# A change to a kernel

A Trainium2 kernel in raw Bass for eight cores. Each change is traced through the code before it is run; then its result is given, and at the end why.

## The inputs

From the reference program:

~~~python
kernel_name = 'mk_recurrent_d1_jaxref_1024_739be9'
~~~

The reference program's inputs, by name, type and shape, before any split over the cores:

~~~text
L0_attn_x: float32 [16, 4096, 1024]
L0_attn_time_decay: float32 [1024]
L0_attn_time_first: float32 [1024]
L0_attn_time_mix_k: float32 [1, 1, 1024]
L0_attn_time_mix_v: float32 [1, 1, 1024]
L0_attn_time_mix_r: float32 [1, 1, 1024]
L0_attn_Wk: float32 [1024, 1024]
L0_attn_Wv: float32 [1024, 1024]
L0_attn_Wr: float32 [1024, 1024]
L0_attn_Wo: float32 [1024, 1024]
L0_ffn_W_fc: float32 [4096, 1024]
L0_ffn_b_fc: float32 [4096]
L0_ffn_A_fc: float32 [16, 1024]
L0_ffn_B_fc: float32 [4096, 16]
L0_ffn_W_proj: float32 [1024, 4096]
L0_ffn_b_proj: float32 [1024]
L0_ffn_A_proj: float32 [16, 4096]
L0_ffn_B_proj: float32 [1024, 16]
~~~

## The kernel

This version passes the check below. Parts that the changes do not touch are left out, as marked.

~~~python
import numpy as np
import ml_dtypes
import concourse.bass as bass
import concourse.mybir as mybir
from concourse.bass_utils import run_bass_kernel_spmd
from contextlib import ExitStack
F32 = mybir.dt.float32
BF16 = mybir.dt.bfloat16
AF = mybir.ActivationFunctionType
ALU = mybir.AluOpType
AX = mybir.AxisListType
BF = ml_dtypes.bfloat16
C = 1024
CB = 8
FF = 4096
FB = 32
R = 16
TC = 512
NCH = 16
NCORE = 8
ROWS = 2 * 4096
XW = TC + 2
NSLAB = 56
RING = 8
MAGIC = 12582912.0
CAP = float(2 ** 40)
A_LEN = 50
def use_mid(i):
    return A_LEN * i + (8 if i == 0 else 0)
def use_r(i, db):
    return A_LEN * i + db + (0 if i == 0 else 1)
def use_fc(i, fb):
    return A_LEN * i + 9 + fb
def use_mid2(i):
    return A_LEN * i + 41
def use_pj(i, g):
    return A_LEN * i + 42 + g
def slab_r(i, db):
    return NSLAB * i + db
def slab_fc(i, fb):
    return NSLAB * i + 8 + 6 * (fb // 4) + fb % 4 + (2 if i == 0 else 0)
def slab_k(i, db):
    return NSLAB * i + 8 + 6 * db + (0 if i == 0 else 4)
def slab_v(i, db):
    return slab_k(i, db) + 1
def is_cast(n):
    if n < NSLAB:
        return n < 8 or (n - 8) % 6 < 2
    return n < NSLAB + 8 or (n < 2 * NSLAB and (n - NSLAB - 8) % 6 >= 4)
def is_rounded(n):
    return n < NSLAB and not is_cast(n)
def is_kept(n):
    return is_rounded(n) or (n >= NSLAB and is_cast(n))
def landed(n):
    return 16 * sum(1 for m in range(n % RING, n + 1, RING)
                    if is_cast(m) == is_cast(n) and not is_rounded(m))
def kept(n):
    return 16 * sum(1 for m in range(n % RING, n, RING) if is_kept(m))
FC_REST = [fb for fb in range(FB) if fb % 4]
FC_AT = [24 + fb // 4 if fb % 4 == 0 else FC_REST.index(fb) for fb in range(FB)]
PJ_AT = [16, 17, 18, 19] + list(range(16)) + list(range(20, 32))
def build_nc():
    nc = bass.Bass("TRN2", target_bir_lowering=False,
                   dynamic_dma_scratch_size=2048)
    def din(name, shape, dt=F32):
        return nc.dram_tensor(name, shape, dt, kind="ExternalInput").ap()
    xd = din("xd", [ROWS, C])
    y = nc.dram_tensor("y", [ROWS, C], F32, kind="ExternalOutput").ap()
# ... lines 69 to 77 left out
    def scratch(name, shape):
        return nc.dram_tensor(name, shape, BF16, kind="Internal").ap()
    wk_s = scratch("wk_s", [C, C]); wv_s = scratch("wv_s", [C, C])
    wr_s = scratch("wr_s", [C, C]); wfc_s = scratch("wfc_s", [FF, C])
    with ExitStack() as ctx:
        def sb(name, shape, dt=F32):
            return ctx.enter_context(nc.sbuf_tensor(name, shape, dt))
# ... lines 85 to 88 left out
        with nc.sbuf_tensor("first", [128, 2048], F32) as staged:
# ... lines 90 to 119 left out
        with nc.sbuf_tensor("stg", [128, 32 * 1024], F32) as staged:
# ... lines 121 to 129 left out
        def place(n, count=1):
            return stg[:, n * 1024:(n + count) * 1024]
# ... lines 132 to 136 left out
        PA = ctx.enter_context(nc.psum_tensor("PA", [128, 2048], F32))
        PK = ctx.enter_context(nc.psum_tensor("PK", [128, 1024], F32))
        PV = ctx.enter_context(nc.psum_tensor("PV", [128, 1024], F32))
        def sem(name):
            return ctx.enter_context(nc.semaphore("sem_" + name))
        pe_small = sem("pe_small"); pe_T = sem("pe_T")
        pe_mid = sem("pe_mid"); pe_w = sem("pe_w"); pe_fc = sem("pe_fc")
        pe_mid2 = sem("pe_mid2"); pe_pj = sem("pe_pj"); pe_o = sem("pe_o")
        a_A = sem("a_A"); a_T = sem("a_T"); a_ew = sem("a_ew"); a_q = sem("a_q"); a_fq = sem("a_fq")
        a_lv = sem("a_lv"); a_rs = sem("a_rs")
        a_a = sem("a_a"); a_b = sem("a_b"); a_e = sem("a_e")
        a_ln = sem("a_ln"); a_rd = sem("a_rd")
        v_const = sem("v_const"); v_vw = sem("v_vw")
        v_pm = sem("v_pm"); v_pmx = sem("v_pmx"); v_am = sem("v_am"); v_sc = sem("v_sc")
        v_scale = sem("v_scale"); v_inv = sem("v_inv"); v_qd = sem("v_qd")
        v_fq = sem("v_fq"); v_tr = sem("v_tr"); v_q1 = sem("v_q1"); v_bs = sem("v_bs")
# ... lines 153 to 172 left out
        N_SMALL = 5
        ALONE = (3, 7, 11, 15)
        MOVED = {41: 1, 42: -1}
        def bank_a(n):
            if n >= A_LEN:
                n += MOVED.get(n % A_LEN, 0)
            return PA[:, (n % 4) * 512:(n % 4 + 1) * 512]
        def bank_k(db):
            return PK[:, (db % 2) * 512:(db % 2 + 1) * 512]
        def bank_v(db):
            return PV[:, (db % 2) * 512:(db % 2 + 1) * 512]
        def bank_t(tb):
            return bank_k(tb).bitcast(BF16)
        def slot(n):
            return ring[:, (n % RING) * 1024:(n % RING + 1) * 1024]
# ... lines 188 to 193 left out
        with nc.Block() as block:
            @block.tensor
            def _(e):
                def open_a(n):
                    if n >= A_LEN and n % A_LEN in (41, 42, 45):
                        e.wait_ge(a_A, n - 3 + {41: 1, 42: -1, 45: 1}[n % A_LEN])
                    elif n >= 4:
                        e.wait_ge(a_A, n - 3)
                    return bank_a(n)
                def slab(n):
                    if is_rounded(n):
                        e.wait_ge(v_fq, 4 * ((n - 8) // 6) + (n - 8) % 6 - 1)
                    else:
                        e.wait_ge((q_cs if is_cast(n) else q_sl)[n % RING], landed(n))
                    return slot(n)
                def turn(c, tb):
                    e.wait_ge(v_xn, 4 * c + tb + 1)
                    if tb >= 2:
                        e.wait_ge(a_T, 4 * c + tb - 1)
                    elif c > 0:
                        e.wait_ge(v_e1, 8 * (c - 1) + 7 + tb)
                    for cb in range(CB):
                        t = e.transpose(bank_t(tb)[:, cb * 128:(cb + 1) * 128],
                                        xnn[:, tb * 1024 + cb * 128:
                                            tb * 1024 + (cb + 1) * 128], s_eyeb[:, :])
                    t.then_inc(pe_T, 1)
                def product(dst, w, rhs, width, off, done):
                    for cb in range(CB):
                        o = cb * width + off
                        t = e.matmul(dst, w[:, cb * 128:(cb + 1) * 128],
                                     rhs[:, o:o + 512], start=(cb == 0), stop=(cb == 7))
                    t.then_inc(done, 1)
                def middle(i):
                    p = open_a(use_mid(i))
                    for cb in range(CB):
                        if i > 0 and cb == 0:
                            e.wait_ge(a_T, 4 * (i + 1))
                        o = cb * XW + 2
                        t = e.matmul(p, afc[:, cb * 128:(cb + 1) * 128],
                                     xn_ct[:, o:o + 512], start=(cb == 0), stop=(cb == 7))
                    t.then_inc(pe_mid, 1)
                def receive(i):
                    e.wait_ge(v_mr, 8 * (i + 1))
                    for db in range(8):
                        p = open_a(use_r(i, db))
                        product(p, slab(slab_r(i, db)), xr, 512, 0, pe_w)
                def key_value(i, db):
                    if db == 0:
                        e.wait_ge(v_mv, 8 * (i + 1))
                    if i == 0 and db == 1:
                        e.wait_ge(v_scale, 1)
                    if db >= 2 or i > 0:
                        e.wait_ge(v_e1, 8 * i + db - 1)
                    product(bank_k(db), slab(slab_k(i, db)), xk, 512, 0, pe_w)
                    if db >= 2:
                        e.wait_ge(v_bv, 8 * i + db - 1)
                    elif i > 0:
                        e.wait_ge(v_sg, 8 * (i - 1) + 7 + db)
                    product(bank_v(db), slab(slab_v(i, db)), xv, 512, 0, pe_w)
                def expand(i, db):
                    for fb in range(4 * db, 4 * db + 4):
                        p = open_a(use_fc(i, fb))
                        w = slab(slab_fc(i, fb))
                        for cb in range(CB):
                            o = cb * XW + 2
                            t = e.matmul(p, w[:, cb * 128:(cb + 1) * 128],
                                         xn_ct[:, o:o + 512], start=(cb == 0), stop=False)
                        t.then_inc(pe_w, 1)
                    if db == 0:
                        e.wait_ge(a_A, use_mid(i) + 1)
                    for j in range(4):
                        t = e.matmul(bank_a(use_fc(i, 4 * db + j)),
                                     bfc[32 * j:32 * j + 32, db * 128:(db + 1) * 128],
                                     mid[32 * j:32 * j + 32, :], start=False, stop=True,
                                     tile_position=(32 * j, 0))
                    t.then_inc(pe_fc, 1)
                def project(i, g):
                    tb, half = g // 2, g % 2
                    p = open_a(use_pj(i, g))
                    for fb in range(FB):
                        if g == 0 and fb >= 28:
                            e.wait_ge(a_A, use_fc(i, fb) + 1)
                        o = fb * 1024 + half * 512
                        e.matmul(p, h[:, fb * 512 + tb * 128:fb * 512 + (tb + 1) * 128],
                                 wpj[:, o:o + 512], start=(fb == 0), stop=False)
                def project_end(i, g):
                    tb, half = g // 2, g % 2
                    if g == 0:
                        e.wait_ge(a_A, use_mid2(i) + 1)
                        if i == 0:
                            e.wait_ge(q_hml, 16 * 3)
                    e.matmul(bank_a(use_pj(i, g)), mid2[:, tb * 128:(tb + 1) * 128],
                             bpj[:, half * 512:(half + 1) * 512],
                             start=False, stop=True).then_inc(pe_pj, 1)
                def project_first():
                    for g in range(3):
                        open_a(use_pj(0, g))
                    for fb in range(FB):
                        if fb % 2 == 0:
                            e.wait_ge(v_qd, fb // 2 + 1)
                        for g in range(3):
                            tb, half = g // 2, g % 2
                            o = fb * 1024 + half * 512
                            e.matmul(bank_a(use_pj(0, g)),
                                     h[:, fb * 512 + tb * 128:fb * 512 + (tb + 1) * 128],
                                     wpj[:, o:o + 512], start=(fb == 0), stop=False)
                def magnitude(m):
                    if m == 1:
                        e.wait_ge(v_e1, 8)
                        e.wait_ge(v_bv, 8)
                    e.wait_ge(v_pmx, m + 1)
                    e.transpose(PK[0:1, 512:640], am[:, 0:1], s_eyef[:, :]
                                ).then_inc(pe_small, 1)
                    e.wait_ge(v_am, m + 1)
                    e.matmul(PV[:, 512:513], s_ones[:, :], am[0:1, 1:2],
                             start=True, stop=True).then_inc(pe_small, 1)
                def middle2(i):
                    p = open_a(use_mid2(i))
                    if i == 0:
                        e.wait_ge(a_A, use_fc(i, FB - 1) + 1)
                    for fb in range(FB):
                        j = fb % 4
                        t = e.matmul(p[32 * j:32 * j + 32, :], apj[:, fb * 32:(fb + 1) * 32],
                                     h[:, fb * 512:(fb + 1) * 512],
                                     start=(fb < 4), stop=(fb >= FB - 4),
                                     tile_position=(0, 32 * j))
                    t.then_inc(pe_mid2, 1)
                def output(i, g):
                    tb, half = g // 2, g % 2
                    if g == 0:
                        if i == 0:
                            e.wait_ge(q_wo, 16 * 8)
                        e.wait_ge(v_rw, 8 * (i + 1))
                    else:
                        if g >= 2:
                            e.wait_ge(v_sg, 8 * i + g - 1)
                    for cb in range(CB):
                        o = cb * 512 + tb * 128
                        wo_at = cb * 1024 + half * 512
                        t = e.matmul(bank_v(g), sr[:, o:o + 128], wo[:, wo_at:wo_at + 512],
                                     start=(cb == 0), stop=(cb == 7))
                    t.then_inc(pe_o, 1)
                e.wait_ge(q_small, 16 * N_SMALL)
                for tb in range(4):
                    turn(0, tb)
                receive(0)
                e.wait_ge(q_a, 16 * 10)
                middle(0)
                key_value(0, 0)
                magnitude(0)
                expand(0, 0)
                for db in range(1, 8):
                    key_value(0, db)
                    expand(0, db)
                middle2(0)
                for tb in range(4):
                    turn(1, tb)
                magnitude(1)
                project_first()
                for g in range(3):
                    project_end(0, g)
                project(0, 3)
                for g in range(3):
                    output(0, g)
                project_end(0, 3)
                output(0, 3)
                for g in range(4, 8):
                    project(0, g)
                    project_end(0, g)
                    output(0, g)
                for i in range(1, NCH):
                    middle(i)
                    receive(i)
                    for db in range(8):
                        expand(i, db)
                        key_value(i, db)
                    project(i, 0)
                    if i + 1 < NCH:
                        turn(i + 1, 0)
# ... lines 373 to 387 left out
            def _(e):
                def tokens(c, tb):
                    if c == 0 and tb >= 2:
                        return first[:, (tb - 2) * 1024:(tb - 1) * 1024]
                    return xld[:, tb % 2 * 1024:(tb % 2 + 1) * 1024]
                def stats(c, tb):
                    m = 4 * c + tb
                    s = tb % 2
                    e.wait_ge(q_x[s], 16 * (m // 2 + 1))
                    if c > 0:
                        e.wait_ge(v_ag, m - 3)
                    for half in range(2):
                        e.bn_stats(st[:, tb * 12 + half * 6:tb * 12 + half * 6 + 6],
                                   tokens(c, tb)[:, half * 512:half * 512 + 512]
                                   ).then_inc(v_st, 1)
                    if c > 0:
                        e.wait_ge(v_xn, m - 3)
                        e.wait_ge(a_lv, 2 * c - 2 + tb // 2 + 1)
                    e.wait_ge(v_st, 2 * m + 2)
                    e.bn_aggr(mv[:, 2 * tb:2 * tb + 2], st[:, tb * 12:tb * 12 + 12]
                              ).then_inc(v_ag, 1)
                def normalise(c, tb):
                    m = 4 * c + tb
                    e.wait_ge(a_rs, 2 * c + tb // 2 + 1)
                    e.wait_ge(v_ag, m + 1)
                    if c == 1:
                        e.wait_ge(v_fq, 6)
                    elif c > 1:
                        e.wait_ge(pe_T, m - 3)
                    e.tensor_scalar(xnn[:, tb * 1024:(tb + 1) * 1024],
                                    tokens(c, tb),
                                    mv[:, 2 * tb:2 * tb + 1], rs[:, tb:tb + 1],
                                    ALU.subtract, ALU.mult).then_inc(v_xn, 1)
                def previous(c):
                    if c % 8 == 0:
                        e.memset(xn3[:, :, 1:2], 0.0).then_inc(v_pv, 1)
                    else:
                        e.wait_ge(v_mv, 8 * c)
                        e.tensor_copy(xn3[:, :, 1:2], xn3[:, :, 513:514]
                                      ).then_inc(v_pv, 1)
                def mix(c, cb):
# ... lines 429 to 432 left out
                    if cb == 0:
                        e.wait_ge(a_T, 4 * (c + 1))
                        e.wait_ge(v_pv, c + 1)
                        if c > 0:
# ... lines 437 to 502 left out
                def wkv_tail(i, db):
                    k = 8 * i + db
                    e.wait_ge(a_rd, k + 1)
                    e.wait_ge(v_num, k + 1)
                    e.tensor_tensor(num[:, :], num[:, :], den[:, :], ALU.mult
                                    ).then_inc(v_t1, 1)
                    e.wait_ge(v_t1, k + 1)
                    e.wait_ge(a_A, use_r(i, db) + 1)
                    e.tensor_tensor(sr[:, db * 512:(db + 1) * 512], num[:, :],
                                    sr[:, db * 512:(db + 1) * 512], ALU.mult
                                    ).then_inc(v_rw, 1)
                def final(i, g):
                    n = 8 * i + g
                    s, gs = n % 3, g % 2
                    gate = gt[:, gs * 512:(gs + 1) * 512]
                    rest = xres[:, s * 512:(s + 1) * 512]
                    e.wait_ge(a_A, use_pj(i, g) + 1)
                    e.wait_ge(pe_o, n + 1)
                    e.tensor_tensor(gate, gate, bank_v(g), ALU.mult).then_inc(v_sg, 1)
                    e.wait_ge(v_sg, n + 1)
                    e.wait_ge(q_xr[s], 16 * (n // 3 + 1))
                    e.tensor_tensor(rest, rest, gate, ALU.add).then_inc(v_y, 1)
# ... lines 525 to 534 left out
                def largest(s, at, count):
                    e.tensor_reduce(pm[:, s:s + 1], place(at, count), AX.X, ALU.max,
                                    apply_absolute_value=True).then_inc(v_pm, 1)
                def largest_fc(s):
                    e.wait_ge(q_stg[s], 16)
                    largest(s, 4 * s, 4)
                def largest_proj(s):
                    e.wait_ge(q_pj[s - 1], 16)
                    if s == 1:
                        largest(13 + s, 4, 2)
                    else:
                        largest(13 + s, 3 * s, 3)
                def largest_transit(t):
                    e.wait_ge(q_tr, 16 * (t + 1))
                    e.tensor_reduce(pm[:, 8 + t:9 + t], transit, AX.X, ALU.max,
                                    apply_absolute_value=True).then_inc(v_tr, 1)
                def scale(m):
                    if m == 0:
                        e.wait_ge(v_pm, 8)
                        e.tensor_reduce(am[:, 0:1], pm[:, 0:8], AX.X, ALU.max
                                        ).then_inc(v_pmx, 1)
                    else:
                        e.wait_ge(v_pm, 15)
                        e.wait_ge(v_tr, 6)
                        e.wait_ge(pe_small, 2)
                        e.tensor_reduce(am[:, 0:1], pm[:, 8:21], AX.X, ALU.max
                                        ).then_inc(v_pmx, 1)
                    e.wait_ge(pe_small, 2 * m + 1)
                    e.tensor_reduce(am[0:1, 1:2], PK[0:1, 512:640], AX.X, ALU.max
                                    ).then_inc(v_am, 1)
                    e.wait_ge(pe_small, 2 * m + 2)
                    e.tensor_scalar(scl[:, 3 * m:3 * m + 1], PV[:, 512:513], 1.0 / 127.0,
                                    None, ALU.mult).then_inc(v_scale, 1)
                    e.wait_ge(v_scale, m + 1)
                    e.reciprocal(scl[:, 3 * m + 1:3 * m + 2], scl[:, 3 * m:3 * m + 1]
                                 ).then_inc(v_inv, 1)
                    e.wait_ge(v_inv, m + 1)
                    e.tensor_scalar(scl[:, 3 * m + 2:3 * m + 3],
                                    scl[:, 3 * m + 1:3 * m + 2], 2.0, None, ALU.mult
                                    ).then_inc(v_sc, 1)
                def round_fc(fb):
                    n = slab_fc(0, fb)
                    e.wait_ge(a_fq, fb + 1)
                    e.wait_ge(pe_w, n - RING + 1)
                    if kept(n) > 0:
                        e.wait_ge(q_st[n % RING], kept(n))
                    e.tensor_scalar(slot(n), place(FC_AT[fb]), MAGIC, 127.0,
                                    ALU.subtract, ALU.min).then_inc(v_fq, 1)
                def round_proj(j):
                    if 10 <= j < 15:
                        e.wait_ge(q_rr[j - 10], 16)
                    if j in ALONE:
                        e.tensor_scalar(pairs[j], pairs[j], scl[:, 4:5], MAGIC,
                                        ALU.mult, ALU.add).then_inc(v_q1, 1)
                        e.wait_ge(v_q1, ALONE.index(j) + 1)
                    else:
                        e.wait_ge(a_q, j + 1 - sum(1 for a in ALONE if a < j))
                    if j > 0:
                        e.wait_ge(v_qd, j)
                    e.tensor_scalar(wpj[:, j * 2048:(j + 1) * 2048],
                                    first[:, :] if j == 0 else pairs[j], MAGIC, 127.0,
                                    ALU.subtract, ALU.min).then_inc(v_qd, 1)
                def split_bias():
                    e.wait_ge(v_sc, 2)
                    e.tensor_scalar(bt[:, :], vec[:, 72:80], scl[:, 4:5], None, ALU.mult
                                    ).then_inc(v_bs, 1)
                    for n in range(3):
                        part = bh[:, 8 * n:8 * n + 8]
                        e.wait_ge(v_bs, 2 * n + 1)
                        e.tensor_copy(part, bt[:, :]).then_inc(v_bs, 1)
                        if n < 2:
                            e.wait_ge(v_bs, 2 * n + 2)
                            e.tensor_tensor(bt[:, :], bt[:, :], part, ALU.subtract
                                            ).then_inc(v_bs, 1)
                largest_fc(1)
                for cb in range(CB):
                    mix(0, cb)
                for s in (2, 3, 4, 5, 6, 7, 0):
                    largest_fc(s)
                scale(0)
                e.memset(car[:, :], 0.0).then_inc(v_car, 1)
                for s in range(8):
                    wkv_front(0, s)
                    if s == 0:
                        for fb in range(4):
                            round_fc(fb)
                    if s > 0:
                        wkv_tail(0, s - 1)
                    wkv_back(0, s)
                    if s == 3:
                        normalise(1, 0)
                        normalise(1, 1)
                        previous(1)
                    if s == 6:
                        normalise(1, 2)
                        normalise(1, 3)
                    if s < 7:
                        for fb in range(4 * s + 4, 4 * s + 8):
                            round_fc(fb)
                    if s < 6:
                        largest_transit(s)
                    if s >= 2:
                        largest_proj(s - 1)
                    if s == 1:
                        stats(1, 0)
                        stats(1, 1)
                    if s == 4:
                        stats(1, 2)
                        stats(1, 3)
                wkv_tail(0, 7)
                largest_proj(7)
                scale(1)
                split_bias()
                for j in range(16):
                    round_proj(j)
                for g in range(8):
                    final(0, g)
                    if 1 <= g <= 4:
                        mix(1, 2 * g - 2)
                        mix(1, 2 * g - 1)
                for i in range(1, NCH):
                    ahead = i + 1 < NCH
                    if i % 8 == 0:
                        e.wait_ge(v_co, 8 * i)
                        e.memset(car[:, :], 0.0).then_inc(v_car, 1)
                    if ahead:
                        stats(i + 1, 0)
                        stats(i + 1, 1)
                    for db in range(8):
                        wkv_front(i, db)
                        if db > 0:
                            wkv_tail(i, db - 1)
                        wkv_back(i, db)
                        if ahead:
                            if db == 1:
                                normalise(i + 1, 0)
                                normalise(i + 1, 1)
                                previous(i + 1)
                            if db == 3:
                                stats(i + 1, 2)
                                stats(i + 1, 3)
                            if db == 5:
                                normalise(i + 1, 2)
                                normalise(i + 1, 3)
                    wkv_tail(i, 7)
                    for g in range(8):
                        final(i, g)
                        if ahead and 1 <= g <= 4:
                            mix(i + 1, 2 * g - 2)
                            mix(i + 1, 2 * g - 1)
            @block.scalar
            def _(e):
                def deviation(c, pair):
                    lo = 2 * pair
                    e.wait_ge(v_ag, 4 * c + lo + 2)
                    if c > 0:
                        e.wait_ge(v_xn, 4 * (c - 1) + lo + 2)
                    e.activation(out=rs[:, lo:lo + 2],
                                 in_=mv3[:, lo:lo + 2, 1:2].rearrange("p t one -> p (t one)"),
                                 func=AF.Ln, bias=cst[:, 0:1]).then_inc(a_lv, 1)
                    e.wait_ge(a_lv, 2 * c + pair + 1)
                    e.activation(out=rs[:, lo:lo + 2], in_=rs[:, lo:lo + 2], func=AF.Exp,
                                 scale=-0.5).then_inc(a_rs, 1)
                def turned(c, tb):
                    e.wait_ge(pe_T, 4 * c + tb + 1)
                    if tb == 0 and c > 0:
                        e.wait_ge(pe_fc, 8 * c)
                        e.wait_ge(v_pv, c + 1)
                    e.copy(xn3[:, :, 2 + tb * 128:2 + (tb + 1) * 128],
                           bank_t(tb).rearrange("p (cb t) -> p cb t", t=128)
                           ).then_inc(a_T, 1)
                def inverse(i, db):
                    k = 8 * i + db
                    e.wait_ge(v_den, k + 1)
                    e.activation(out=den[:, :], in_=den[:, :], func=AF.Ln
                                 ).then_inc(a_ln, 1)
                    e.wait_ge(a_ln, k + 1)
                    e.activation(out=den[:, :], in_=den[:, :], func=AF.Exp, scale=-1.0
                                 ).then_inc(a_rd, 1)
                def terms(i, db):
                    k = 8 * i + db
                    e.wait_ge(v_e1, k + 1)
                    e.activation(out=ab[:, 0:512], in_=e1[:, :], func=AF.Exp, scale=-1.0,
                                 bias=vw[:, db:db + 1]).then_inc(a_a, 1)
                    e.activation(out=ab[:, 512:1024], in_=e1[:, :], func=AF.Exp,
                                 bias=ew[:, db:db + 1]).then_inc(a_b, 1)
                    e.activation(out=ee[:, :], in_=e1[:, :], func=AF.Exp,
                                 bias=vec[:, 8 + db:9 + db]).then_inc(a_e, 1)
                def gate(i, g):
                    n = use_pj(i, g)
                    e.wait_ge(pe_pj, 8 * i + g + 1)
                    if 8 * i + g >= 2:
                        e.wait_ge(v_y, 8 * i + g - 1)
                    e.activation(out=gt[:, (g % 2) * 512:(g % 2 + 1) * 512], in_=bank_a(n),
                                 func=AF.Silu, scale=scl[:, 3:4]).then_inc(a_A, 1)
                e.wait_ge(q_small, 16 * N_SMALL)
                e.activation(out=ew[:, :], in_=vec[:, 0:8], func=AF.Exp).then_inc(a_ew, 1)
                e.wait_ge(v_const, 2)
                deviation(0, 0)
                deviation(0, 1)
                for tb in range(4):
                    turned(0, tb)
                def sigmoid(i, db):
                    e.wait_ge(pe_w, slab_r(i, db) + 1)
                    if i > 0 and db == 0:
                        e.wait_ge(pe_o, 8 * i)
                    e.activation(out=sr[:, db * 512:(db + 1) * 512],
                                 in_=bank_a(use_r(i, db)), func=AF.Sigmoid
                                 ).then_inc(a_A, 1)
                def middle(i):
                    e.wait_ge(pe_mid, i + 1)
                    if i > 0:
                        e.wait_ge(pe_fc, 8 * i)
                    e.activation(out=mid[:, :], in_=bank_a(use_mid(i)),
                                 func=AF.Copy, scale=scl[:, 2:3]).then_inc(a_A, 1)
                def middle2(i):
                    e.wait_ge(pe_mid2, i + 1)
                    e.activation(out=mid2[:, :], in_=bank_a(use_mid2(i)), func=AF.Identity,
                                 scale=scl[:, 5:6], bias=s_ones3[:, 0:1]).then_inc(a_A, 1)
                def gelu(i, fb):
                    e.wait_ge(pe_fc, 8 * i + fb // 4 + 1)
                    if i > 0 and fb == 0:
                        e.wait_ge(pe_pj, 8 * i)
                    e.activation(out=h[:, fb * 512:(fb + 1) * 512],
                                 in_=bank_a(use_fc(i, fb)), func=AF.Gelu,
                                 scale=scl[:, 0:1], bias=vec[:, 40 + fb:41 + fb]
                                 ).then_inc(a_A, 1)
                def quotient_fc(fb):
                    part = place(FC_AT[fb])
                    e.activation(out=part, in_=part, func=AF.Identity, scale=scl[:, 1:2],
                                 bias=cst[:, 1:2]).then_inc(a_fq, 1)
                def stage_proj(s):
                    e.wait_ge(v_fq, 4 * s + 4)
                    at, count = (4, 2) if s == 1 else (3 * s, 3)
                    n = at - 4
                    e.dma_start(out=place(at, count).rearrange("p (i c) -> p i c", i=count),
                                in_=w_wpj[n * 128:(n + count) * 128, :].rearrange(
                                    "(i p) c -> p i c", p=128)).then_inc(q_pj[s - 1], 16)
                def pass_pair(t):
                    if t > 0:
                        e.wait_ge(v_tr, t)
                    n = 20 + 2 * t
                    e.dma_start(out=transit.rearrange("p (i c) -> p i c", i=2),
                                in_=w_wpj[n * 128:(n + 2) * 128, :].rearrange(
                                    "(i p) c -> p i c", p=128)).then_inc(q_tr, 16)
                for db in range(8):
                    sigmoid(0, db)
                e.wait_ge(v_sc, 1)
                pass_pair(0)
                for fb in range(4):
                    quotient_fc(fb)
                middle(0)
                terms(0, 0)
                for fb in range(4, 8):
                    quotient_fc(fb)
                for db in range(8):
                    if db > 0:
                        inverse(0, db - 1)
                        terms(0, db)
                        stage_proj(db)
                        if db < 6:
                            pass_pair(db)
                    if db == 2 or db == 5:
                        deviation(1, db // 3)
                    for fb in range(4 * db, 4 * db + 4):
                        gelu(0, fb)
                    if db < 6:
                        for fb in range(4 * db + 8, 4 * db + 12):
                            quotient_fc(fb)
                for tb in range(4):
                    turned(1, tb)
                inverse(0, 7)
                e.wait_ge(v_sc, 2)
                e.wait_ge(v_rw, 8)
                for j in range(16):
                    if 10 <= j < 15:
                        e.wait_ge(q_rr[j - 10], 16)
                    if j not in ALONE:
                        e.activation(out=first[:, :] if j == 0 else pairs[j], in_=pairs[j], func=AF.Identity,
                                     scale=scl[:, 4:5], bias=cst[:, 1:2]).then_inc(a_q, 1)
                middle2(0)
                for g in range(8):
                    gate(0, g)
                for i in range(1, NCH):
                    ahead = i + 1 < NCH
                    middle(i)
                    for db in range(8):
                        sigmoid(i, db)
                    for db in range(8):
                        for fb in range(4 * db, 4 * db + 4):
                            gelu(i, fb)
                        if db > 0:
                            inverse(i, db - 1)
                        if ahead and db % 4 == 0:
                            deviation(i + 1, db // 4)
                        terms(i, db)
                    inverse(i, 7)
                    if ahead:
                        turned(i + 1, 0)
                        turned(i + 1, 1)
                    middle2(i)
                    if ahead:
                        turned(i + 1, 2)
                        turned(i + 1, 3)
                    for g in range(8):
                        gate(i, g)
            @block.gpsimd
            def _(e):
                def cast_slab(n, src, row):
                    if n >= RING:
                        e.wait_ge(pe_w, n - RING + 1)
                    if kept(n) > 0:
                        e.wait_ge(q_st[n % RING], kept(n))
                    e.dma_start(out=slot(n), in_=src[row * 128:(row + 1) * 128, :]
                                ).then_inc(q_cs[n % RING], 16)
                def fetch_pair(j):
                    n = 2 * j
                    e.dma_start(out=pairs[j].rearrange("p (i c) -> p i c", i=2),
                                in_=w_wpj[n * 128:(n + 2) * 128, :].rearrange(
                                    "(i p) c -> p i c", p=128)).then_inc(q_rr[j - 10], 16)
                for s in range(2):
                    e.wait_ge(q_x[s], 16 * 2)
                for db in range(8):
                    cast_slab(slab_r(0, db), w_wr, db)
                e.memset(bfc[:, :], 0.0).then_inc(g_pad, 1)
                e.wait_ge(g_pad, 1)
                e.memset(bpj[:, :], 0.0).then_inc(g_pad, 1)
                e.wait_ge(g_pad, 2)
                e.dma_start(out=afc[:, :], in_=w_afc[:, :]).then_inc(q_a, 16)
                e.dma_start(out=apj[:, :], in_=w_apj[:, :]).then_inc(q_a, 16)
                for j in range(4):
                    e.dma_start(out=bfc[32 * j:32 * j + R, :],
                                in_=w_bfcB[R * j:R * (j + 1), :]).then_inc(q_a, 16)
                    e.dma_start(out=bpj[32 * j:32 * j + R, :], in_=w_bpjB[:, :]
                                ).then_inc(q_a, 16)
                for db in range(8):
                    cast_slab(slab_k(0, db), w_wk, db)
                    cast_slab(slab_v(0, db), w_wv, db)
                e.wait_ge(pe_w, slab_k(0, 7) + 1)
                fetch_pair(12)
                e.wait_ge(pe_w, slab_v(0, 7) + 1)
                fetch_pair(13)
                for s in range(4):
                    e.wait_ge(q_st[s], kept(NSLAB + s))
                fetch_pair(10)
                e.wait_ge(pe_w, NSLAB)
                for s in range(4, 8):
                    e.wait_ge(q_st[s], kept(NSLAB + s))
                fetch_pair(11)
                e.wait_ge(v_den, 8)
                e.wait_ge(v_p, 8)
                e.wait_ge(v_num, 8)
                fetch_pair(14)
                e.wait_ge(v_bs, 6)
                for n in range(3):
                    e.dma_start(out=bpj[32 * n + R:32 * n + R + 1, :].rearrange(
                        "one (p j) -> one p j", j=8),
                        in_=bh[:, 8 * n:8 * n + 8]).then_inc(q_hml, 16)
                e.wait_ge(v_qd, 10)
                for db in range(8):
                    e.dma_start(out=wo[:, db * 1024:(db + 1) * 1024],
                                in_=w_wo[db * 128:(db + 1) * 128, :]).then_inc(q_wo, 16)
                e.wait_ge(v_qd, 12)
                for db in range(8):
                    cast_slab(slab_r(1, db), w_wr, db)
                for db in range(8):
                    cast_slab(slab_k(1, db), w_wk, db)
                    cast_slab(slab_v(1, db), w_wv, db)
            @block.sync
            def _(e):
                def fetch_x(c, tb):
                    m = 4 * c + tb
                    s = tb % 2
                    room = xld[:, s * 1024:(s + 1) * 1024]
                    if c == 0 and tb >= 2:
                        room = first[:, s * 1024:(s + 1) * 1024]
                    elif m >= 2:
                        e.wait_ge(v_xn, m - 1)
                    if c == 1 and tb < 2:
                        e.wait_ge(v_fq, 3)
                    e.dma_start(out=room,
                                in_=xd[m * 128:(m + 1) * 128, :]).then_inc(q_x[s], 16)
                def fetch_slab(n, src, row):
                    e.wait_ge(pe_w, n - RING + 1)
                    if is_kept(n - RING):
                        e.wait_ge(q_st[n % RING], kept(n))
                    e.dma_start(out=slot(n), in_=src[row * 128:(row + 1) * 128, :]
                                ).then_inc(q_sl[n % RING], 16)
                def fetch_rest(n):
                    s, i, g = n % 3, n // 8, n % 8
                    if n >= 3:
                        e.wait_ge(q_y[s], 16 * (n // 3))
                    r0 = i * TC + (g // 2) * 128
                    e.dma_start(out=xres[:, s * 512:(s + 1) * 512],
                                in_=xd[r0:r0 + 128, (g % 2) * 512:(g % 2 + 1) * 512]
                                ).then_inc(q_xr[s], 16)
                def store(n):
                    s, i, g = n % 3, n // 8, n % 8
                    r0 = i * TC + (g // 2) * 128
                    e.wait_ge(v_y, n + 1)
                    e.dma_start(out=y[r0:r0 + 128, (g % 2) * 512:(g % 2 + 1) * 512],
                                in_=xres[:, s * 512:(s + 1) * 512]).then_inc(q_y[s], 16)
                def stage_fc(s):
                    e.dma_start(out=place(4 * s, 4).rearrange("p (i c) -> p i c", i=4),
                                in_=w_wfc[s * 512:(s + 1) * 512, :].rearrange(
                                    "(i p) c -> p i c", p=128)).then_inc(q_stg[s], 16)
                def keep_cast(n, dst, row):
                    e.wait_ge(q_cs[n % RING], landed(n))
                    e.dma_start(out=dst[row * 128:(row + 1) * 128, :], in_=slot(n)
                                ).then_inc(q_st[n % RING], 16)
                def keep_fc(fb):
                    n = slab_fc(0, fb)
                    e.wait_ge(v_fq, fb + 1)
                    e.dma_start(out=wfc_s[fb * 128:(fb + 1) * 128, :], in_=slot(n)
                                ).then_inc(q_st[n % RING], 16)
                for tb in range(4):
                    fetch_x(0, tb)
                e.dma_start(out=vec[:, :], in_=w_vec[:, :]).then_inc(q_small, 16)
                e.dma_start(out=s_eyeb[:, :], in_=eye_b[:, :]).then_inc(q_small, 16)
                e.dma_start(out=s_eyef[:, :], in_=eye_f[:, :]).then_inc(q_small, 16)
                e.dma_start(out=s_ones[:, :], in_=ones1[:, :]).then_inc(q_small, 16)
                e.dma_start(out=s_ones3[:, :], in_=ones3[:, :]).then_inc(q_small, 16)
                for s in range(1, 8):
                    stage_fc(s)
                e.wait_ge(v_xn, 4)
                e.wait_ge(pe_T, 4)
                stage_fc(0)
                for fb in range(4):
                    keep_fc(fb)
                for s in range(7):
                    for fb in range(4 * s + 4, 4 * s + 8):
                        keep_fc(fb)
                    if s == 0:
                        fetch_x(1, 0)
                        fetch_x(1, 1)
                    if s == 3:
                        fetch_x(1, 2)
                        fetch_x(1, 3)
                    if s == 6:
                        fetch_x(2, 0)
                        fetch_x(2, 1)
                e.wait_ge(v_qd, 16)
                for n in range(3):
                    fetch_rest(n)
                for i in range(NCH):
                    if i == 1:
                        for s in range(RING):
                            e.wait_ge(q_st[s], kept(NSLAB + s))
                        for db in range(8):
                            keep_cast(slab_r(1, db), wr_s, db)
                    if i > 0:
                        for db in range(8):
                            for fb in range(4 * db, 4 * db + 4):
                                fetch_slab(slab_fc(i, fb), wfc_s, fb)
                            if i == 1:
                                if db > 0:
                                    keep_cast(slab_k(1, db - 1), wk_s, db - 1)
                                    keep_cast(slab_v(1, db - 1), wv_s, db - 1)
                            else:
                                fetch_slab(slab_k(i, db), wk_s, db)
                                fetch_slab(slab_v(i, db), wv_s, db)
                            if i + 1 < NCH and db == 3:
                                fetch_x(i + 1, 2)
                                fetch_x(i + 1, 3)
                            if i + 2 < NCH and db == 7:
                                fetch_x(i + 2, 0)
                                fetch_x(i + 2, 1)
                        if i == 1:
                            keep_cast(slab_k(1, 7), wk_s, 7)
                            keep_cast(slab_v(1, 7), wv_s, 7)
                            for s in range(RING):
                                e.wait_ge(q_st[s], kept(2 * NSLAB + s))
                        if i + 1 < NCH:
                            for db in range(8):
                                fetch_slab(slab_r(i + 1, db), wr_s, db)
                    for g in range(8):
                        store(8 * i + g)
                        if 8 * i + g + 3 < 8 * NCH:
                            fetch_rest(8 * i + g + 3)
                for s in range(3):
                    e.wait_ge(q_y[s], 16 * len(range(s, 8 * NCH, 3)))
    return nc
_NC_CACHE = [None]
def kernel(L0_attn_x, L0_attn_time_decay, L0_attn_time_first, L0_attn_time_mix_k,
           L0_attn_time_mix_v, L0_attn_time_mix_r, L0_attn_Wk, L0_attn_Wv,
           L0_attn_Wr, L0_attn_Wo, L0_ffn_W_fc, L0_ffn_b_fc, L0_ffn_A_fc,
           L0_ffn_B_fc, L0_ffn_W_proj, L0_ffn_b_proj, L0_ffn_A_proj,
           L0_ffn_B_proj):
    f32 = lambda a: np.asarray(a, dtype=np.float32)
    x = np.ascontiguousarray(f32(L0_attn_x))
    def cols(a):
        return f32(a).reshape(-1, 128).T
    def slabs(w):
        n = w.shape[0] // 128
        return np.ascontiguousarray(
            f32(w).reshape(n, 128, 8, 128).transpose(0, 3, 2, 1).reshape(n * 128, 1024))
    def blocks(w, order):
        return np.ascontiguousarray(w.reshape(-1, 128, C)[order].reshape(-1, C))
    def taps(a, width, at):
        n = a.shape[1] // 128
        t = f32(a).reshape(R, n, 128).transpose(2, 1, 0)
        out = np.zeros((128, n, width), dtype=np.float32)
        for c in at:
            out[:, :, c:c + R] = t
        return out.reshape(128, n * width)
    ones3 = np.zeros((128, 1), dtype=np.float32)
    ones3[[R, 32 + R, 64 + R]] = 1.0
    common = {
        "w_vec": np.ascontiguousarray(np.concatenate(
            [cols(L0_attn_time_decay), cols(L0_attn_time_first), cols(L0_attn_time_mix_k),
             cols(L0_attn_time_mix_v), cols(L0_attn_time_mix_r), cols(L0_ffn_b_fc),
             f32(L0_ffn_b_proj).reshape(128, 8)], axis=1)),
        "w_wk": slabs(f32(L0_attn_Wk)), "w_wv": slabs(f32(L0_attn_Wv)),
        "w_wr": slabs(f32(L0_attn_Wr)),
        "w_wo": np.ascontiguousarray(f32(L0_attn_Wo).T),
        "w_wfc": blocks(slabs(f32(L0_ffn_W_fc)), [FC_AT.index(n) for n in range(FB)]),
        "w_wpj": blocks(f32(L0_ffn_W_proj).T, PJ_AT),
        "w_afc": taps(f32(L0_ffn_A_fc), 128, (0, 32, 64, 96)),
        "w_apj": taps(f32(L0_ffn_A_proj), 32, (0,)),
        "w_bfcB": np.ascontiguousarray(
            f32(L0_ffn_B_fc).reshape(8, 4, 128, R).transpose(1, 3, 0, 2).reshape(4 * R, C)),
        "w_bpjB": np.ascontiguousarray(f32(L0_ffn_B_proj).T),
        "eye_f": np.eye(128, dtype=np.float32),
        "eye_b": np.eye(128).astype(BF),
        "ones3": ones3,
        "ones1": np.ones((1, 128), dtype=np.float32),
    }
    in_maps = []
    for c in range(NCORE):
        m = dict(common)
        m["xd"] = np.ascontiguousarray(x[2 * c:2 * c + 2].reshape(ROWS, C))
        in_maps.append(m)
    if _NC_CACHE[0] is None:
        _NC_CACHE[0] = build_nc()
    nc = _NC_CACHE[0]
    res = run_bass_kernel_spmd(nc, in_maps, core_ids=list(range(NCORE)))
    out = np.empty((16, 4096, 1024), dtype=np.float32)
    for c in range(NCORE):
        out[2 * c:2 * c + 2] = res.results[c]["y"].reshape(2, 4096, 1024)
    return out
~~~

## The check

Each version is built for the chip and then run in the instruction-level simulator with its race detector on. The run must end, and the outputs must be finite and agree with the reference within bounds. A version can fail by a data race, a semaphore race, a deadlock, NaN or inf, wrong values, a read of memory that it has not written, or a refusal by the build. The simulator fills memory that was never written with NaN and refuses most reads of bytes that still belong to an earlier tile.

## Change 1, to the kernel above

~~~diff
--- before.py
+++ after.py
@@ -301,6 +301,7 @@
                     if m == 1:
                         e.wait_ge(v_e1, 8)
                         e.wait_ge(v_bv, 8)
+                        e.wait_ge(a_T, 8)
                     e.wait_ge(v_pmx, m + 1)
                     e.transpose(PK[0:1, 512:640], am[:, 0:1], s_eyef[:, :]
                                 ).then_inc(pe_small, 1)
@@ -631,8 +632,6 @@
                     if s < 7:
                         for fb in range(4 * s + 4, 4 * s + 8):
                             round_fc(fb)
-                    if s < 6:
-                        largest_transit(s)
                     if s >= 2:
                         largest_proj(s - 1)
                     if s == 1:
@@ -641,6 +640,8 @@
                     if s == 4:
                         stats(1, 2)
                         stats(1, 3)
+                    if s < 6:
+                        largest_transit(s)
                 wkv_tail(0, 7)
                 largest_proj(7)
                 scale(1)
@@ -791,19 +792,19 @@
                     if db > 0:
                         inverse(0, db - 1)
                         terms(0, db)
-                        stage_proj(db)
                         if db < 6:
                             pass_pair(db)
+                        stage_proj(db)
                     if db == 2 or db == 5:
                         deviation(1, db // 3)
-                    for fb in range(4 * db, 4 * db + 4):
-                        gelu(0, fb)
                     if db < 6:
                         for fb in range(4 * db + 8, 4 * db + 12):
                             quotient_fc(fb)
+                    for fb in range(4 * db, 4 * db + 4):
+                        gelu(0, fb)
+                inverse(0, 7)
                 for tb in range(4):
                     turned(1, tb)
-                inverse(0, 7)
                 e.wait_ge(v_sc, 2)
                 e.wait_ge(v_rw, 8)
                 for j in range(16):
@@ -868,6 +869,8 @@
                     e.dma_start(out=bpj[32 * j:32 * j + R, :], in_=w_bpjB[:, :]
                                 ).then_inc(q_a, 16)
                 for db in range(8):
+                    if db == 1:
+                        e.wait_ge(v_pm, 8)
                     cast_slab(slab_k(0, db), w_wk, db)
                     cast_slab(slab_v(0, db), w_wv, db)
                 e.wait_ge(pe_w, slab_k(0, 7) + 1)
@@ -980,8 +983,6 @@
                     if i == 1:
                         for s in range(RING):
                             e.wait_ge(q_st[s], kept(NSLAB + s))
-                        for db in range(8):
-                            keep_cast(slab_r(1, db), wr_s, db)
                     if i > 0:
                         for db in range(8):
                             for fb in range(4 * db, 4 * db + 4):
@@ -1011,6 +1012,9 @@
                         store(8 * i + g)
                         if 8 * i + g + 3 < 8 * NCH:
                             fetch_rest(8 * i + g + 3)
+                        if i == 0 and g >= 4:
+                            for db in (2 * g - 8, 2 * g - 7):
+                                keep_cast(slab_r(1, db), wr_s, db)
                 for s in range(3):
                     e.wait_ge(q_y[s], 16 * len(range(s, 8 * NCH, 3)))
     return nc
~~~

### Trace

1. Hunks in order. (a) `magnitude(1)` on TensorE gains `e.wait_ge(a_T, 8)`; it concerns PK's second bank. (b, c) VectorE moves `largest_transit(s)` from after `round_fc` to the end of trip s; `v_tr`, `transit`. (d) ScalarE swaps `pass_pair` with `stage_proj`, puts `quotient_fc` before `gelu`, and moves `inverse(0, 7)` ahead of `turned(1, tb)`; `stg` places, `h`, `a_rd`, `a_T`. (e) GpSimd waits `v_pm >= 8` before the K cast of db 1. (f, g) Sync moves the eight `keep_cast(slab_r(1, db))` from the start of i = 1 into i = 0, g = 4..7; `q_cs`, `q_st`, `wr_s`.

2. Hunk (a) with the inverse move. `turn(1, 3)` writes `bank_t(3)`, which is `bank_k(1)`, PK columns 512..1023. `magnitude(1)` writes `PK[0:1, 512:640]`. Formerly `a_rd` 8 stood behind `turned(1, 3)` on ScalarE's FIFO, so `v_pmx` 2 carried that order through `wkv_tail(0, 7)`. With `inverse(0, 7)` first, it no longer does. Is the bank then exposed? `turned` increments `a_T` to 5, 6, 7, 8, and the new wait at 8 covers the last ScalarE read. PV's second bank stays under `v_bv >= 8`.

3. Can (a) hang? ScalarE's `inverse(0, 7)` needs `v_den` 8. `turn(1, 2)` needs `a_T` 5 and so now waits for it. The lines of `wkv_front` and `wkv_back` are left out; in the printed order, VectorE trip 7 follows `normalise(1, 3)` of trip 6, and no printed wait there asks for `a_T` above 4 before `mix(1, 0)`. `turned(1, 0)` wants `pe_fc` 8 and `v_pv` 2: the final `expand(0, 7)`, and `previous(1)` in trip 3. All precede.

4. Consumers of the earlier `a_rd`: `wkv_tail(0, 7)`, then `v_rw` 8, then the projection quotients. `mix(1, 0)` carries its own `a_T` 8, so it does not need the old order.

5. Transit loop. ScalarE at db waits `v_tr >= db`, given by VectorE trip db-1. For db = 1: trip 0 runs rounds 4..7, whose quotients were issued before the loop, then transit 0. For db = 2: trip 1 now puts `stats(1, 0)` and `stats(1, 1)` first, wanting `q_x` 48 from `fetch_x(1, ·)`, which stands on Sync behind `keep_fc(7)`, `v_fq` 8, reached in trip 0. For db = 5: trip 4 has `largest_proj(3)`, staged at ScalarE db 3, and `stats(1, 2)`, whose fetch wants `v_xn` 5 from trip 3 and `keep_fc(19)` from trip 3. `stats(1, 3)` wants `a_lv` 2, given at the start.

6. Does a round before that transit need a later ScalarE instruction? Round 4db+3 has n = 6db+13 and needs `pe_w` 6db+6, thus two products of `expand(0, db-1)`. `open_a` for fb 4db-3 asks for the evacuation of fb 4db-7, a gelu in ScalarE trip db-2. The quotients for 4db..4db+3 are also issued in trip db-2. Behind `pass_pair(db)` nothing is needed.

7. `stage_proj(db)` keeps its `v_fq >= 4*s + 4`: s = 2 writes places 6..8, s = 7 writes 21..23, and after that count the FC_REST places up to 3s+2 have been rounded. Delaying it cannot lose data; `largest_proj(db)` waits `q_pj` in trip db+1.

8. Quotients before gelu: `quotient_fc(4db+8..)` touches places of later slabs, including 24+db+2. The layout of `h` is left out. Should group db of `h` share place 24+db, `pe_fc` db+1 already implies slab 4db was rounded. The quotients have no wait of their own.

9. Hunk (e): `v_pm` 8 comes from eight `largest_fc`. They need `q_stg`, `mix(0)`, and for slab 0 `pe_T` 4. `mix(0)` is partly left out; its printed `a_T` 4 comes from the initial turns. K and V of db 0 are cast before the wait, and `bfc` and `afc` were loaded. No cycle appears.

10. Hunks (f, g): `keep_cast(56 + db)` waits `q_cs[db]`. The cast on GpSimd wants `v_qd` 12, already passed since Sync waited `v_qd` 16, and `pe_w` 49..56, all in chunk 0. At g = 4 Sync has issued `fetch_rest(7)` before blocking, so `final(0, 5..7)` have their residuals.

11. May the later `e.wait_ge(q_st[s], kept(NSLAB + s))` be met by the new stores instead of the old? `cast_slab` waits `q_st` at `kept(n)` before writing the slot, and `keep_cast` waits for that cast. So the full old count precedes the new +16; `wfc_s` has landed, as the Trainium skill's DMA page requires of completion counts. `fetch_slab(64)` still waits `kept(64)`, including the new store, before overwriting slot 0.

12. Weighing: the riskiest change is the lost `a_rd`-to-`a_T` order over PK, closed by `e.wait_ge(a_T, 8)`. The early stores are closed by `q_cs` and the cast's own `q_st` wait. No fault was found in the printed lines; a pass is forecast.

Verdict before the run: it passes the check (chance of passing: 90 in 100).

### Result

The version passed the check. It also gave the right result on a Trainium2 chip.

## Why change 1 passed

A near version failed with a data race:

~~~text
PsumBankConflict: PSUM bank conflict (core 0): PE WRITE(PK) and the earlier Activation READ(PK) both use PSUM bank 5, partitions 0-31, and nothing orders them: the earlier instruction is Activation instruction #143 and engine PE is only synchronized with Activation instructions through #141.
Prior Instruction I-23346 : ACT TensorCopy out=[dt.bfloat16@xn_ct_set+386:[[4112, 128], [514, 8], [1, 128]]] in=[dt.bfloat16@PK_set+1024:[[2048, 128], [1, 1024]]]  update:S[sem_a_T]++1
[cut]
~~~

From that version to this one:

~~~diff
--- before.py
+++ after.py
@@ -302,4 +302,5 @@
                         e.wait_ge(v_e1, 8)
                         e.wait_ge(v_bv, 8)
+                        e.wait_ge(a_T, 8)
                     e.wait_ge(v_pmx, m + 1)
                     e.transpose(PK[0:1, 512:640], am[:, 0:1], s_eyef[:, :]
~~~

The easiest place to break was `e.transpose(PK[0:1, 512:640], ...)` in `magnitude(1)`. It writes PK's second bank, which ScalarE's `turned(1, 3)` reads as `bank_t(3)`. In the old order `inverse(0, 7)` stood behind the four `turned(1, tb)`, so `a_rd` at 8 came after those reads, and `wkv_tail(0, 7)` and `v_pmx` carried that order to TensorE. Change 1 moves `inverse(0, 7)` ahead and drops that path. The added `e.wait_ge(a_T, 8)` replaces it directly.

The near version differs only by lacking that line. Its message fits: the output offset 386 is 2 + 3·128, so the read is block 3, and it updates `sem_a_T`. With 139 ScalarE instructions before `turned(1, 0)`, counted without waits, #141 is `turned(1, 1)`, the last that TensorE knows through the wait for `a_T` 6 in `turn(1, 3)`, and #143 is `turned(1, 3)`. The PE instruction is not named in the printed part, but this transpose is TensorE's only write to that bank between `turn(1, 3)` and the wait for `a_A` 42 in `project_end(0, 0)`, a count that `middle2(0)` gives after `turned(1, 3)`.

The rule comes from the Trainium skill's PSUM page and the message: two engines on one bank and quadrant must be ordered, whatever the columns.

The trace in hindsight. The forecast was right. Step 2 decided it: it saw that `a_rd` 8 no longer follows `turned(1, 3)` and that the wait at 8 covers the last read. The slab, semaphore and residual counts of steps 5, 6, 7, 10 and 11 hold on recount. Steps 3 and 9 rested partly on left-out lines of `wkv_front`, `wkv_back` and `mix`, and step 8 guessed at the layout of `h`; the pass settles those for the simulator, and the right result on the chip is one run.

To carry over. When an instruction that signals is moved ahead of PSUM reads on its own engine, check which later writer of that bank was ordered after the reads only through that signal, and whether a new wait counts the last read.
